# CIN kernel: starting the third layer's weight split and G split inside the last group, with the first w2 pieces placed in the layer-0 weight buffers

A Trainium2 kernel in raw Bass, reviewed for correctness before it was run.

## The reference

~~~python
import numpy as np
import jax
import jax.numpy as jnp
def _softmax(x, axis=-1):
    return jax.nn.softmax(x, axis=axis)
def _gelu(x):
    return jax.nn.gelu(x, approximate=True)
def _silu(x):
    return jax.nn.silu(x)
def _sigmoid(x):
    return jax.nn.sigmoid(x)
def _layernorm(x, axis=-1, eps=1e-05):
    m = jnp.mean(x, axis=axis, keepdims=True)
    v = jnp.var(x, axis=axis, keepdims=True)
    return (x - m) / jnp.sqrt(v + eps)
def _scatter_add(tgt, idx, src, axis=0):
    return tgt.at[idx].add(src)
def _segment_sum(src, seg, n):
    return jax.ops.segment_sum(src, seg, n)
kernel_name = 'mk_rec_standalone_d1_rec_r8_11a73a'
def setup_inputs(seed: int=0):
    np.random.seed(seed)
    _w = jnp.asarray
    def _rec_inputs():
        import jax
        import jax.numpy as jnp
        _rk = jax.random.key(seed)
        r_x = -0.000611745 + 1.00059 * jax.random.normal(jax.random.fold_in(_rk, 1), (512, 39, 16), jnp.float32)
        return r_x
    r_x = _rec_inputs()
    def _L0_rec_setup():
        import jax, jax.numpy as jnp
        import numpy as np
        F0 = 39
        CIN_SIZES = [128, 128, 128]
        B, D = (512, 16)
        def _cin_forward(x, weights, biases):
            x0 = x
            xk = x
            fields = [F0] + CIN_SIZES
            outs = []
            for idx, s in enumerate(CIN_SIZES):
                fk = fields[idx]
                w = weights[idx].reshape(F0, fk, s)
                out = jnp.einsum('bid,bjd,ijs->bsd', x0, xk, w) + biases[idx][None, :, None]
                outs.append(out)
                xk = out
            res = jnp.concatenate(outs[1:], axis=1)
            return jnp.sum(res, axis=-1)
        key = jax.random.key(seed)
        ks = jax.random.split(key, 7)
        fields = [F0] + CIN_SIZES
        inp = {'x': jax.random.normal(ks[0], (B, F0, D), dtype=jnp.float32)}
        for i, s in enumerate(CIN_SIZES):
            m = fields[i] * F0
            inp[f'w{i}'] = jax.random.normal(ks[1 + 2 * i], (m, s), dtype=jnp.float32) * (2.0 / (m + s)) ** 0.5
            inp[f'b{i}'] = jax.random.normal(ks[2 + 2 * i], (s,), dtype=jnp.float32) * 0.02
        return inp
    _L0_rec_all = _L0_rec_setup()
    _L0_rec_in = {k: v for k, v in _L0_rec_all.items() if k in ('w0', 'b0', 'w1', 'b1', 'w2', 'b2')}
    del _L0_rec_all
    return {'r_x': r_x, 'L0_rec_w0': _L0_rec_in['w0'], 'L0_rec_b0': _L0_rec_in['b0'], 'L0_rec_w1': _L0_rec_in['w1'], 'L0_rec_b1': _L0_rec_in['b1'], 'L0_rec_w2': _L0_rec_in['w2'], 'L0_rec_b2': _L0_rec_in['b2']}
def reference(r_x, L0_rec_w0, L0_rec_b0, L0_rec_w1, L0_rec_b1, L0_rec_w2, L0_rec_b2):
    import jax
    import jax.numpy as jnp
    def _L0_rec_ref(x, w0, b0, w1, b1, w2, b2):
        import jax, jax.numpy as jnp
        import numpy as np
        F0 = 39
        CIN_SIZES = [128, 128, 128]
        B, D = (512, 16)
        def _cin_forward(x, weights, biases):
            x0 = x
            xk = x
            fields = [F0] + CIN_SIZES
            outs = []
            for idx, s in enumerate(CIN_SIZES):
                fk = fields[idx]
                w = weights[idx].reshape(F0, fk, s)
                out = jnp.einsum('bid,bjd,ijs->bsd', x0, xk, w) + biases[idx][None, :, None]
                outs.append(out)
                xk = out
            res = jnp.concatenate(outs[1:], axis=1)
            return jnp.sum(res, axis=-1)
        return _cin_forward(x, [w0, w1, w2], [b0, b1, b2])
    y = _L0_rec_ref(r_x, L0_rec_w0, L0_rec_b0, L0_rec_w1, L0_rec_b1, L0_rec_w2, L0_rec_b2)
    return y
_drawn_inputs = setup_inputs
def setup_inputs(seed=0):
    import zlib
    import numpy as np
    out = dict(_drawn_inputs(seed))
    spreads = {}
    factors = {'L0_rec_b0': 3.951}
    for name, (base, spread) in spreads.items():
        noise = np.random.default_rng([zlib.crc32(name.encode()), seed]).standard_normal(out[name].shape)
        drawn = base * np.exp(spread * noise) if base else spread * noise
        out[name] = jnp.asarray(drawn.astype(out[name].dtype))
    for name, factor in factors.items():
        out[name] = (out[name] * factor).astype(out[name].dtype)
    return out
~~~

## The kernel before

This version passed the check below.

~~~python
import concourse.bass as bass
from concourse import mybir
from contextlib import ExitStack
B, F, D, S = 512, 39, 16, 128
P = 128
N = B * D
NT = N // P
TG = 4
NG = NT // TG
GN = TG * P
BT = P // D
BG = TG * BT
PG = 2
SHIFTS = F // 2 + 1
SC = P // F
NCH = -(-SHIFTS // SC)
ROWS = [F * min(SC, SHIFTS - SC * c) for c in range(NCH)]
R = F * SC
XB = [(0, 4), (4, NCH)]
QI = 4
NQ = -(-F // QI)
WIDE = [min(QI, F - QI * k) for k in range(NQ)]
GQ = TG * NQ
VQ = [1, 3, 6, 8]
SQ = [0, 2, 4, 5, 7, 9]
NV, NS = len(VQ), len(SQ)
VOPS = QI * NV
ACC, SUM, RAW = 0, QI, 2 * QI
BIAS = RAW + WIDE[SQ[-1]]
SLOTS = BIAS + 1
ADDS = NS - 3
FOLD = 3
GC = F + 1
RING = 3
VBODY, SBODY = NV * TG * PG, NS * TG * PG
PAIRS_U, ROUND_U, SPLIT_U, LAYER0_U, SPACE = -3, 0, 3, 8, 4
def chunk_steps(u0):
    return {(u0 + SPACE * c) % GQ: (c, 1 if u0 + SPACE * c >= 0 else 2) for c in range(NCH)}
def early(u0):
    return [c for c in range(NCH) if u0 + SPACE * c < 0]
H0_ROUND_AT, H0_SPLIT_AT = 34, 36
FOLD_AT = [3, 6, 8]
INTO_G_AT = 1
COPY_G_AT = 4
BLOCKS_AT = 3
SUM_AT = [4, 5, 7]
HB = B // 2
HG = NG // 2
W2S = NCH * GN // 512
GR = 8
LATE = [1, 12]
LATE_COPY = [4, 15]
LATE_FOLD = [1, 3, 5]
W2_ROUND_AT = {4: 0, 8: 1, 9: 2}
W2_SPLIT_AT = {9: 0}
def last_use(index, ring, body):
    bank = index % ring
    same = [j for j in range(index) if j % ring == bank]
    return same[-1] if same else max(j for j in range(body) if j % ring == bank) - body
def build(nc, xt2, xn, w0p, w0q, w1, w2, b0, b1, b2, mask, ident, out):
    f32 = mybir.dt.float32
    f32r = mybir.dt.float32r
    ALU = mybir.AluOpType
    ACT = mybir.ActivationFunctionType
    AX = mybir.AxisListType
    ctx = ExitStack()
    with ctx:
        def sb(name, shape, dt=f32):
            return ctx.enter_context(nc.sbuf_tensor(name, shape, dt))
        def pb(name):
            return ctx.enter_context(nc.psum_tensor(name, [P, 512], f32))
        def sem(name):
            return ctx.enter_context(nc.semaphore(name))
        w0h = sb("w0h", [R, NCH, S], f32r)
        w0l = sb("w0l", [R, NCH, S], f32r)
        wh = sb("wh", [P, F * S], f32r)
        wl = sb("wl", [P, F * S], f32r)
        xa = [sb(f"xa{p}", [R, GN]) for p in range(2)]
        xb = sb("xb", [P, NCH, GN])
        xg = [sb(f"xg{p}", [P, TG, F]) for p in range(2)]
        xs = [sb(f"xs{p}", [P, TG, 2, F]) for p in range(2)]
        zf = [sb(f"zf{p}", [R, GN]) for p in range(2)]
        zh = [sb(f"zh{p}", [P, GN], f32r) for p in range(2)]
        zl = [sb(f"zl{p}", [P, GN], f32r) for p in range(2)]
        h0h = [sb(f"h0h{p}", [P, GN], f32r) for p in range(2)]
        h0l = [sb(f"h0l{p}", [P, GN], f32r) for p in range(2)]
        prod = sb("prod", [P, NS - 1, QI * S])
        slots = [sb(f"slots{p}", [P, SLOTS, S]) for p in range(2)]
        h1 = sb("h1", [P, S])
        h1h = sb("h1h", [P, S], f32r)
        h1l = sb("h1l", [P, S], f32r)
        xblk = [sb(f"xblk{p}", [P, 2, GC, BT], f32r) for p in range(2)]
        gg = [sb(f"gg{p}", [P, GC, BG]) for p in range(2)]
        G = sb("G", [P, NG, GC, BG])
        b0c = sb("b0c", [P, 1])
        b2c = sb("b2c", [P, 1])
        b2d = sb("b2d", [P, 1])
        msk = sb("msk", [P, BT])
        idn = sb("idn", [P, P])
        one = sb("one", [P, 1])
        def staged(rows, g, n):
            return G[0:rows, g:g - (-n // (GC * BG)), :, :].rearrange("p g c b -> p (g c b)")[:, 0:n]
        w0a, w0b, w0f = (staged(R, g, NCH * S).rearrange("p (c s) -> p c s", c=NCH) for g in range(3))
        w1f = staged(P, NG + (-F * S // (GC * BG)), F * S)
        w2f = xb[:, :, :].rearrange("p c n -> p (c n)")
        y1s, y2s = (s[:, :, :].rearrange("p c s -> p (c s)")[:, 0:B] for s in slots)
        osb = prod
        gh = [b[:, n * HB:(n + 1) * HB] for b in (h0h[0], *zh, h0h[1]) for n in range(2)]
        gl = [b[:, n * HB:(n + 1) * HB] for b in (h0l[0], *zl, h0l[1]) for n in range(2)]
        bankv = [pb(f"bankv{n}") for n in range(RING)]
        banks = [pb(f"banks{n}") for n in range(RING)]
        bankh = pb("bankh")
        bankg = pb("bankg")
        s_const = sem("const_loaded")
        s_w0in = sem("w0_loaded")
        s_w1in = [sem(f"w1_loaded{k}") for k in range(0, NQ, 2)]
        s_w2in = [sem(f"w2_loaded{n}") for n in range(2)]
        s_x = [sem(f"x_loaded{p}") for p in range(2)]
        s_xp = [sem(f"x_pairs_loaded{n}") for n in range(len(XB))]
        s_w0 = sem("w0_split")
        s_wh = sem("w_rounded")
        s_wl = sem("w_split")
        s_wv = sem("w2_rounded_by_vector")
        s_b2 = sem("b2_scaled")
        s_z = sem("pairs_made")
        s_zh = sem("pairs_rounded")
        s_zl = sem("pairs_split")
        s_l0 = sem("pairs_used")
        s_h0h = sem("h0_rounded")
        s_h0l = sem("h0_split")
        s_t = sem("quad_ready")
        s_v = sem("products_added")
        s_s = sem("quad_multiplied")
        s_q = sem("products_summed")
        s_f = sem("tile_folded")
        s_xs = sem("x_split")
        s_xk = sem("blocks_ready")
        s_mk = sem("constants_ready")
        s_g = sem("g_ready")
        s_ge = sem("g_copied")
        s_gs = [sem(f"g_stored{p}") for p in range(2)]
        s_gh = sem("g_rounded")
        s_gl = sem("g_split")
        s_gp = sem("g_split_by_gpsimd")
        s_gu = sem("g_used")
        s_yc = sem("y_halves_copied")
        s_yt = sem("y_turned")
        s_yo = sem("y_copied")
        s_out = sem("y_stored")
        block = ctx.enter_context(nc.Block())
        def bodies(eng, body):
            body(0, True, False)
            with eng.Fori(1, NG // PG - 1) as r:
                body(r, False, False)
            body(NG // PG - 1, False, True)
        def turns(r):
            for p in range(PG):
                for q in range(TG):
                    g = r * PG + p
                    yield g, p, q, g * TG + q, p * TG + q
        def columns(k):
            return slice(QI * S * k, QI * S * k + S * WIDE[k])
        def w2_staged(k):
            c = columns(k)
            c0 = c.start if k < W2S else c.start - W2S * 512
            return w2f[:, c0:c0 + c.stop - c.start]
        def half(ap):
            return ap.rearrange("p (g b) -> p g b", b=BG)
        def by_gpsimd(m):
            return m >= F and m % 6 == 0
        def earlier_by_gpsimd(m):
            return sum(by_gpsimd(n) for n in range(m))
        def w1_pair(k):
            return slice(QI * S * k, columns(min(k + 1, NQ - 1)).stop)
        @block.sync
        def _(sp):
            def load_pairs(col, p, n):
                x0 = xt2[0:F, bass.ds(col, GN)]
                lo, hi = XB[n]
                for s in range(SC):
                    if n == 0:
                        sp.dma_start(xa[p][s * F:(s + 1) * F, :], x0).then_inc(s_xp[n], 16)
                    m = min(hi, -(-(SHIFTS - s) // SC)) - lo
                    sp.dma_start(xb[s * F:(s + 1) * F, lo:lo + m, :],
                                 bass.AP(x0.tensor, x0.offset + (s + SC * lo) * N, [[N, F], [SC * N, m], [1, GN]])
                                 ).then_inc(s_xp[n], 16)
            def load_columns(tile, p):
                sp.dma_start(xg[p][:, :, :], xn[:, bass.ds(tile, TG), :]).then_inc(s_x[p], 16)
            load_pairs(0, 0, 0)
            load_pairs(0, 0, 1)
            load_columns(0, 0)
            for n, (lo, hi) in enumerate(XB):
                sp.wait_ge(s_z, hi)
                load_pairs(GN, 1, n)
            load_columns(TG, 1)
            def body(r, first, last):
                for p in range(PG):
                    g = r * PG + p
                    col, tile, before = (v if isinstance(v, int) else sp.snap(v)
                                         for v in ((g + 2) * GN, (g + 1) * TG, g - 1))
                    if not (first and p == 0):
                        if first:
                            sp.wait_ge(s_wl, NQ)
                        sp.wait_ge(s_ge, g * TG)
                        sp.dma_start(G[:, bass.ds(before, 1), :, :], gg[1 - p][:, :, :]).then_inc(s_gs[1 - p], 16)
                        if not (last and p == PG - 1):
                            load_columns(tile, 1 - p)
                    if not last:
                        for n, (lo, hi) in enumerate(XB):
                            sp.wait_ge(s_z, (g + 1) * NCH + hi)
                            load_pairs(col, p, n)
                    elif p == 0:
                        sp.wait_ge(s_z, NG * NCH)
                        sp.dma_start(w2f[:, 0:W2S * 512], w2[:, 0:W2S * 512]).then_inc(s_w2in[0], 16)
            bodies(sp, body)
            sp.wait_ge(s_wl, NQ + NQ - W2S)
            sp.dma_start(w2f[:, 0:F * S - W2S * 512], w2[:, W2S * 512:F * S]).then_inc(s_w2in[1], 16)
            sp.wait_ge(s_ge, NT)
            sp.dma_start(G[:, NG - 1:NG, :, :], gg[(NG - 1) % 2][:, :, :]).then_inc(s_gs[(NG - 1) % 2], 16)
            for bt in range(B // P):
                sp.wait_ge(s_yo, bt + 1)
                sp.dma_start(out[bt * P:(bt + 1) * P, :], osb[:, bt, 0:2 * S]).then_inc(s_out, 16)
            sp.wait_ge(s_out, 16 * (B // P))
        @block.scalar
        def _(act):
            act.dma_start(w0a, w0p).then_inc(s_w0in, 16)
            act.dma_start(w0b, w0q).then_inc(s_w0in, 16)
            act.dma_start(b0c[:, :], b0).then_inc(s_const, 16)
            act.dma_start(b2c[:, :], b2).then_inc(s_const, 16)
            for p in range(2):
                act.dma_start(slots[p][:, BIAS, :], b1.partition_broadcast(P)).then_inc(s_const, 16)
            act.dma_start(msk[:, :], mask).then_inc(s_const, 16)
            act.dma_start(idn[:, :], ident).then_inc(s_const, 16)
            for k in range(0, NQ, 2):
                act.dma_start(w1f[:, w1_pair(k)], w1[:, w1_pair(k)]).then_inc(s_w1in[k // 2], 16)
            def round_pairs(g, c, p):
                e = (p + c) % 2
                act.wait_ge(s_z, g * NCH + (c + 1))
                if not (isinstance(g, int) and g == 0 and c < 2):
                    act.wait_ge(s_l0, g * NCH + (c - 1))
                nc.scalar.activation(zh[e][0:ROWS[c], :], zf[e][0:ROWS[c], :], ACT.Copy).then_inc(s_zh, 1)
            def round_h0(g, p):
                act.wait_ge(s_l0, (g + 1) * NCH)
                nc.scalar.activation(h0h[p][:, :], bankh[:, :], ACT.Identity,
                                     bias=b0c[:, 0:1]).then_inc(s_h0h, 1)
            def copy_g(t, ti):
                q, p = ti % TG, ti // TG % 2
                act.wait_ge(s_g, t + 1)
                nc.scalar.activation(gg[p][:, :, q * BT:(q + 1) * BT],
                                     bankg[:, 0:GC * BT].rearrange("p (c b) -> p c b", b=BT),
                                     ACT.Copy).then_inc(s_ge, 1)
            def round_w1(k):
                act.wait_ge(s_w1in[k // 2], 16)
                nc.scalar.activation(wh[:, columns(k)], w1f[:, columns(k)], ACT.Copy).then_inc(s_wh, 1)
            act.wait_ge(s_mk, 3)
            nc.scalar.activation(b2d[:, :], one[:, :], ACT.Identity).then_inc(s_b2, 1)
            act.wait_ge(s_w0, 1)
            nc.scalar.activation(w0h[:, :, :], w0f, ACT.Copy).then_inc(s_w0, 1)
            for c in range(NCH):
                round_pairs(0, c, 0)
                if c >= NCH - 3:
                    round_w1(c - (NCH - 3))
            act.wait_ge(s_const, 16 * 6)
            round_h0(0, 0)
            for k in range(3, NQ):
                round_w1(k)
            for c in early(ROUND_U):
                round_pairs(1, c, 1)
            act.wait_ge(s_b2, 1)
            nc.scalar.mul(b2d[:, :], b2c[:, :], float(D)).then_inc(s_b2, 1)
            def round_w2(k):
                act.wait_ge(s_t, NG * GQ - NQ + k + 1)
                act.wait_ge(s_w2in[k >= W2S], 16)
                nc.scalar.activation(wh[:, columns(k)], w2_staged(k), ACT.Copy).then_inc(s_wh, 1)
            def body(r, first, last):
                for g, p, q, t, ti in turns(r):
                    if q == 0:
                        act.wait_ge(s_x[p], (r + 1) * 16)
                    for k in range(NQ):
                        u = q * NQ + k
                        if k in SQ:
                            n = SQ.index(k)
                            act.wait_ge(s_t, g * GQ + (u + 1))
                            if n == 0 and not (first and ti == 0):
                                act.wait_ge(s_v, t * VOPS + (QI - VOPS))
                            elif n < NS - 1 and not (first and ti == 0):
                                act.wait_ge(s_q, t * ADDS + (max(n - 1, 1) - ADDS))
                            elif n == NS - 1 and not (first and ti < 2):
                                act.wait_ge(s_f, t * FOLD + (1 - 2 * FOLD))
                            bank = banks[(ti * NS + n) % RING]
                            for m in range(WIDE[k]):
                                i = QI * k + m
                                to = prod[:, n, m * S:(m + 1) * S] if n < NS - 1 else slots[ti % 2][:, RAW + m, :]
                                a = nc.scalar.activation(to, bank[:, m * S:(m + 1) * S], ACT.Copy,
                                                         scale=xg[p][:, q, i:i + 1])
                            a.then_inc(s_s, 1)
                        c, ahead = chunk_steps(ROUND_U).get(u, (0, 0))
                        if ahead and not (last and p + ahead >= PG):
                            round_pairs(g + ahead, c, (p + ahead) % 2)
                        if u == H0_ROUND_AT and not (last and p == PG - 1):
                            round_h0(g + 1, 1 - p)
                        if last and ti == TG * PG - 1 and W2_ROUND_AT.get(k, 1) % 2 == 0:
                            round_w2(W2_ROUND_AT[k])
                        if k == COPY_G_AT and not (first and ti < 2):
                            if q == 2 and not first:
                                act.wait_ge(s_gs[p], r * 16)
                            copy_g(t - 2, (ti - 2) % (TG * PG))
            bodies(act, body)
            for h in range(2):
                act.wait_ge(s_gs[0], 16 * (h + 1) * HG // 2)
                act.wait_ge(s_gs[1], 16 * (h + 1) * HG // 2)
                for i in range(F):
                    m = h * F + i
                    if h == 0 and i % (2 * QI) == QI and i // QI + 3 < NQ:
                        round_w2(i // QI + 3)
                    if m >= GR:
                        act.wait_ge(s_gu, m - GR + 1)
                    nc.scalar.activation(half(gh[m % GR]), G[:, h * HG:(h + 1) * HG, i, :],
                                         ACT.Copy).then_inc(s_gh, 1)
                    if h == 0 and i in LATE_COPY:
                        t = NT - 2 + LATE_COPY.index(i)
                        copy_g(t, t % (TG * PG))
                    if h == 1 and i == 4:
                        act.wait_ge(s_b2, 2)
                        act.wait_ge(s_gu, F)
                        act.wait_ge(s_f, NT * FOLD)
                        nc.scalar.activation(half(y1s), G[:, :, F, :], ACT.Copy).then_inc(s_yc, 1)
                        nc.scalar.activation(y2s[:, 0:HB], bankv[0][:, 0:HB], ACT.Identity,
                                             bias=b2d[:, 0:1]).then_inc(s_yc, 1)
            act.wait_ge(s_gu, 2 * F)
            nc.scalar.activation(y2s[:, HB:B], bankv[1][:, 0:HB], ACT.Identity,
                                 bias=b2d[:, 0:1]).then_inc(s_yc, 1)
        @block.vector
        def _(dve):
            def pairs(g, c, p):
                e = (p + c) % 2
                for n, (lo, hi) in enumerate(XB):
                    if c == lo:
                        dve.wait_ge(s_xp[n], (g + 1) * 16 * SC * (2 - n))
                if not (isinstance(g, int) and g == 0 and c < 2):
                    dve.wait_ge(s_zl, g * NCH + (c - 1))
                nc.vector.tensor_tensor(zf[e][0:ROWS[c], :], xa[p][0:ROWS[c], :], xb[0:ROWS[c], c, :],
                                        ALU.mult).then_inc(s_z, 1)
            def split_first(c):
                dve.wait_ge(s_zh, c + 1)
                nc.vector.tensor_tensor(zl[c % 2][0:ROWS[c], :], zf[c % 2][0:ROWS[c], :],
                                        zh[c % 2][0:ROWS[c], :].bitcast(f32), ALU.subtract).then_inc(s_zl, 1)
            def split_h0(g, p):
                dve.wait_ge(s_h0h, g + 1)
                nc.vector.scalar_tensor_tensor(out=h0l[p][:, :], in0=bankh[:, :], scalar=b0c[:, 0:1],
                                               in1=h0h[p][:, :].bitcast(f32), op0=ALU.add,
                                               op1=ALU.subtract).then_inc(s_h0l, 1)
            def fold(t, a, step):
                if step == 0:
                    dve.wait_ge(s_s, (t + 1) * NS)
                    dve.wait_ge(s_q, (t + 1) * ADDS)
                    dve.wait_ge(s_v, (t + 1) * VOPS)
                    if not (isinstance(t, int) and t == 0):
                        dve.wait_ge(s_f, t * FOLD)
                    nc.vector.tensor_reduce(h1[:, :], slots[a][:, :, :].rearrange("p c s -> p s c"),
                                            AX.X, ALU.add).then_inc(s_f, 1)
                elif step == 1:
                    dve.wait_ge(s_f, t * FOLD + 1)
                    if not (isinstance(t, int) and t == 0):
                        dve.wait_ge(s_g, t)
                    nc.vector.tensor_copy(h1h[:, :], h1[:, :]).then_inc(s_f, 1)
                else:
                    dve.wait_ge(s_f, t * FOLD + 2)
                    nc.vector.tensor_tensor(h1l[:, :], h1[:, :], h1h[:, :].bitcast(f32),
                                            ALU.subtract).then_inc(s_f, 1)
            dve.wait_ge(s_w0in, 32)
            nc.vector.tensor_tensor(w0f, w0a, w0b, ALU.add).then_inc(s_w0, 1)
            for c in range(NCH):
                pairs(0, c, 0)
                if c >= 1:
                    split_first(c - 1)
            split_first(NCH - 1)
            for k in range(NQ):
                dve.wait_ge(s_wh, k + 1)
                nc.vector.tensor_tensor(wl[:, columns(k)], w1f[:, columns(k)], wh[:, columns(k)].bitcast(f32),
                                        ALU.subtract).then_inc(s_wl, 1)
                if k == 0:
                    dve.wait_ge(s_const, 16 * 6)
                    split_h0(0, 0)
            for c in early(PAIRS_U):
                pairs(1, c, 1)
            def round_w2(k):
                dve.wait_ge(s_t, NG * GQ - NQ + k + 1)
                dve.wait_ge(s_w2in[k >= W2S], 16)
                nc.vector.tensor_copy(wh[:, columns(k)], w2_staged(k)).then_inc(s_wv, 1)
            def body(r, first, last):
                for g, p, q, t, ti in turns(r):
                    a = ti % 2
                    if q == 0:
                        dve.wait_ge(s_x[p], (r + 1) * 16)
                    for k in range(NQ):
                        u = q * NQ + k
                        if k in VQ:
                            n = VQ.index(k)
                            dve.wait_ge(s_t, g * GQ + (u + 1))
                            if n == 0:
                                dve.wait_ge(s_s, t * NS + 1)
                            for m in range(QI):
                                i = QI * k + m
                                if n:
                                    dve.wait_ge(s_v, t * VOPS + (QI * (n - 1) + m + 1))
                                part = slots[a][:, ACC + m, :]
                                nc.vector.scalar_tensor_tensor(
                                    out=part, in0=bankv[(ti * NV + n) % RING][:, m * S:(m + 1) * S],
                                    scalar=xg[p][:, q, i:i + 1],
                                    in1=part if n else prod[:, 0, m * S:(m + 1) * S],
                                    op0=ALU.mult, op1=ALU.add).then_inc(s_v, 1)
                        c, ahead = chunk_steps(PAIRS_U).get(u, (0, 0))
                        if ahead and not (last and p + ahead >= PG):
                            pairs(g + ahead, c, (p + ahead) % 2)
                        if u == H0_SPLIT_AT and not (last and p == PG - 1):
                            split_h0(g + 1, 1 - p)
                        if last and ti == TG * PG - 1 and W2_ROUND_AT.get(k, 0) % 2:
                            round_w2(W2_ROUND_AT[k])
                        if k in FOLD_AT and not (first and ti == 0):
                            fold(t - 1, 1 - a, FOLD_AT.index(k))
            bodies(dve, body)
            for h in range(2):
                for i in range(F):
                    m = h * F + i
                    if h == 0 and i % (2 * QI) == 0 and i // QI + 3 < NQ:
                        round_w2(i // QI + 3)
                    if not by_gpsimd(m):
                        dve.wait_ge(s_gh, m + 1)
                        nc.vector.tensor_tensor(half(gl[m % GR]), G[:, h * HG:(h + 1) * HG, i, :],
                                                half(gh[m % GR]).bitcast(f32), ALU.subtract).then_inc(s_gl, 1)
                    if h == 0 and i in LATE_FOLD:
                        fold(NT - 1, (NT - 1) % 2, LATE_FOLD.index(i))
            for bt in range(B // P):
                dve.wait_ge(s_yt, bt + 1)
                nc.vector.tensor_copy(osb[:, bt, 0:2 * S], banks[bt % 2][:, 0:2 * S]).then_inc(s_yo, 1)
        @block.gpsimd
        def _(pool):
            for p in range(2):
                nc.gpsimd.memset(xblk[p][:, :, :, :].bitcast(f32), 0.0).then_inc(s_mk, 1)
            nc.gpsimd.memset(one[:, :], 1.0).then_inc(s_mk, 1)
            pool.wait_ge(s_w0, 2)
            nc.gpsimd.tensor_tensor(w0l[:, :, :], w0f, w0h[:, :, :].bitcast(f32), ALU.subtract).then_inc(s_w0, 1)
            pool.wait_ge(s_mk, 3)
            pool.wait_ge(s_const, 16 * 6)
            for p in range(2):
                nc.gpsimd.tensor_copy(xblk[p][:, 0, F, :], msk[:, :]).then_inc(s_mk, 1)
            def split_pairs(g, c, p):
                e = (p + c) % 2
                pool.wait_ge(s_zh, g * NCH + (c + 1))
                nc.gpsimd.tensor_tensor(zl[e][0:ROWS[c], :], zf[e][0:ROWS[c], :],
                                        zh[e][0:ROWS[c], :].bitcast(f32), ALU.subtract).then_inc(s_zl, 1)
            for c in early(SPLIT_U):
                split_pairs(1, c, 1)
            def split_w2(k):
                if k % 2:
                    pool.wait_ge(s_wv, k // 2 + 1)
                else:
                    pool.wait_ge(s_wh, NQ + k // 2 + 1)
                nc.gpsimd.tensor_tensor(wl[:, columns(k)], w2_staged(k), wh[:, columns(k)].bitcast(f32),
                                        ALU.subtract).then_inc(s_wl, 1)
            def body(r, first, last):
                for g, p, q, t, ti in turns(r):
                    a = ti % 2
                    sums = slots[a][:, SUM:SUM + QI, :].rearrange("p c s -> p (c s)")
                    if q == 0:
                        pool.wait_ge(s_x[p], (r + 1) * 16)
                        nc.gpsimd.tensor_tensor(xs[p][:, :, 0, :].bitcast(f32r), xg[p][:, :, :],
                                                one[:, :].unsqueeze(2).broadcast_to([P, TG, F]),
                                                ALU.mult).then_inc(s_xs, 1)
                        pool.wait_ge(s_xs, 2 * g + 1)
                        nc.gpsimd.tensor_tensor(xs[p][:, :, 1, :], xg[p][:, :, :], xs[p][:, :, 0, :],
                                                ALU.subtract).then_inc(s_xs, 1)
                        pool.wait_ge(s_xs, 2 * g + 2)
                    for k in range(NQ):
                        u = q * NQ + k
                        if k in SUM_AT:
                            n = SUM_AT.index(k) + 2
                            pool.wait_ge(s_s, t * NS + (n + 1))
                            if n == 2:
                                if not (first and ti < 2):
                                    pool.wait_ge(s_f, t * FOLD + (1 - 2 * FOLD))
                                nc.gpsimd.tensor_tensor(sums, prod[:, 1, :], prod[:, 2, :],
                                                        ALU.add).then_inc(s_q, 1)
                            else:
                                pool.wait_ge(s_q, t * ADDS + (n - 2))
                                nc.gpsimd.tensor_tensor(sums, sums, prod[:, n, :], ALU.add).then_inc(s_q, 1)
                        c, ahead = chunk_steps(SPLIT_U).get(u, (0, 0))
                        if ahead and not (last and p + ahead >= PG):
                            split_pairs(g + ahead, c, (p + ahead) % 2)
                        if last and ti == TG * PG - 1 and k in W2_SPLIT_AT:
                            split_w2(W2_SPLIT_AT[k])
                        if k == BLOCKS_AT:
                            if first and ti < 2:
                                pool.wait_ge(s_mk, 5)
                            else:
                                pool.wait_ge(s_g, t - 1)
                            nc.gpsimd.tensor_tensor(
                                xblk[a][:, :, 0:F, :], xs[p][:, q, :, :].unsqueeze(3).broadcast_to([P, 2, F, BT]),
                                msk[:, :].unsqueeze(1).unsqueeze(1).broadcast_to([P, 2, F, BT]),
                                ALU.mult).then_inc(s_xk, 1)
            bodies(pool, body)
            for k in range(NQ):
                if k not in W2_SPLIT_AT.values():
                    split_w2(k)
            for m in range(F, 2 * F):
                if by_gpsimd(m):
                    pool.wait_ge(s_gh, m + 1)
                    nc.gpsimd.tensor_tensor(half(gl[m % GR]), G[:, HG:NG, m - F, :],
                                            half(gh[m % GR]).bitcast(f32), ALU.subtract).then_inc(s_gp, 1)
        @block.tensor
        def _(pe):
            def product(o, ah, al, bh, bl, start=True, stop=True):
                nc.tensor.matmul(o, ah, bh, start=start, stop=False)
                nc.tensor.matmul(o, ah, bl, start=False, stop=False)
                return nc.tensor.matmul(o, al, bh, start=False, stop=stop)
            def layer0(g, c, p):
                n, e = ROWS[c], (p + c) % 2
                pe.wait_ge(s_zl, g * NCH + (c + 1))
                product(bankh[:, :], w0h[0:n, c, :], w0l[0:n, c, :], zh[e][0:n, :], zl[e][0:n, :],
                        start=(c == 0), stop=(c == NCH - 1)).then_inc(s_l0, 1)
            def into_g(t, a):
                pe.wait_ge(s_f, (t + 1) * FOLD)
                pe.wait_ge(s_xk, t + 1)
                if not (isinstance(t, int) and t == 0):
                    pe.wait_ge(s_ge, t)
                product(bankg[:, 0:GC * BT], h1h[:, :], h1l[:, :],
                        xblk[a][:, 0, :, :].rearrange("p c b -> p (c b)"),
                        xblk[a][:, 1, :, :].rearrange("p c b -> p (c b)")).then_inc(s_g, 1)
            pe.wait_ge(s_w0, 3)
            for c in range(NCH):
                layer0(0, c, 0)
            def body(r, first, last):
                for g, p, q, t, ti in turns(r):
                    for k in range(NQ):
                        u = q * NQ + k
                        if u == 0:
                            pe.wait_ge(s_h0l, g + 1)
                        if first and ti == 0:
                            pe.wait_ge(s_wl, k + 1)
                        if k in VQ:
                            index = ti * NV + VQ.index(k)
                            before = last_use(index, RING, VBODY)
                            if not (first and before < 0):
                                pe.wait_ge(s_v, t * VOPS + QI * (before + 1 - ti * NV))
                            bank = bankv[index % RING]
                        else:
                            index = ti * NS + SQ.index(k)
                            before = last_use(index, RING, SBODY)
                            if not (first and before < 0):
                                pe.wait_ge(s_s, t * NS + (before + 1 - ti * NS))
                            bank = banks[index % RING]
                        columns_q = slice(q * P, (q + 1) * P)
                        product(bank[:, 0:S * WIDE[k]], h0h[p][:, columns_q], h0l[p][:, columns_q],
                                wh[:, columns(k)], wl[:, columns(k)]).then_inc(s_t, 1)
                        c, ahead = chunk_steps(LAYER0_U).get(u, (0, 0))
                        if ahead and not (last and p + ahead >= PG):
                            if c == 0:
                                pe.wait_ge(s_h0l, g + 1)
                            layer0(g + ahead, c, (p + ahead) % 2)
                        if k == INTO_G_AT and not (first and ti < 2):
                            into_g(t - 2, ti % 2)
            bodies(pe, body)
            for h in range(2):
                for i in range(F):
                    m = h * F + i
                    if h == 0 and i % QI == 0:
                        pe.wait_ge(s_wl, NQ + i // QI + 1)
                    if by_gpsimd(m):
                        pe.wait_ge(s_gp, earlier_by_gpsimd(m) + 1)
                    else:
                        pe.wait_ge(s_gl, m - earlier_by_gpsimd(m) + 1)
                    product(bankv[h][:, 0:HB], wh[:, i * S:(i + 1) * S], wl[:, i * S:(i + 1) * S],
                            gh[m % GR], gl[m % GR], start=(i == 0), stop=(i == F - 1)).then_inc(s_gu, 1)
                    if h == 0 and i in LATE:
                        t = NT - 2 + LATE.index(i)
                        into_g(t, t % 2)
            for bt in range(B // P):
                if bt == 0:
                    pe.wait_ge(s_yc, 2)
                if bt * P == HB:
                    pe.wait_ge(s_yc, 3)
                if bt >= 2:
                    pe.wait_ge(s_yo, bt - 1)
                nc.tensor.transpose(banks[bt % 2][:, 0:S], y1s[:, bt * P:(bt + 1) * P], idn[:, :])
                nc.tensor.transpose(banks[bt % 2][:, S:2 * S], y2s[:, bt * P:(bt + 1) * P],
                                    idn[:, :]).then_inc(s_yt, 1)
def kernel(r_x, L0_rec_w0, L0_rec_b0, L0_rec_w1, L0_rec_b1, L0_rec_w2, L0_rec_b2):
    import numpy as np
    import concourse.bacc as bacc
    from concourse.bass_utils import run_bass_kernel_spmd
    x = np.asarray(r_x)
    xt = x.transpose(1, 0, 2).reshape(F, N)
    w0 = np.asarray(L0_rec_w0).reshape(F, F, S)
    w0p = np.zeros((R, NCH, S), w0.dtype)
    w0q = np.zeros((R, NCH, S), w0.dtype)
    i = np.arange(F)
    for k in range(SHIFTS):
        c, r = divmod(k, SC)
        w0p[r * F:(r + 1) * F, c] = w0[i, (i + k) % F]
        if k:
            w0q[r * F:(r + 1) * F, c] = w0[(i + k) % F, i]
    arrays = {
        "xt2": np.concatenate([xt, xt[:SC * NCH]], axis=0),
        "xn": x.reshape(NT, BT, F, D).transpose(1, 3, 0, 2).reshape(P, NT, F),
        "w0p": w0p,
        "w0q": w0q,
        "w1": np.asarray(L0_rec_w1).reshape(F, S, S).transpose(1, 0, 2).reshape(S, F * S),
        "w2": np.asarray(L0_rec_w2).reshape(F, S, S).transpose(1, 0, 2).reshape(S, F * S),
        "b0": np.asarray(L0_rec_b0).reshape(S, 1),
        "b1": np.asarray(L0_rec_b1).reshape(S),
        "b2": np.asarray(L0_rec_b2).reshape(S, 1),
        "mask": np.kron(np.eye(BT, dtype=np.float32), np.ones((D, 1), np.float32)),
        "ident": np.eye(P, dtype=np.float32),
    }
    nc = bacc.Bacc("TRN2", target_bir_lowering=False, num_devices=1)
    ins, args = {}, []
    for name, a in arrays.items():
        ins[f"in_{name}"] = np.ascontiguousarray(a)
        args.append(nc.dram_tensor(f"in_{name}", a.shape, mybir.dt.from_np(a.dtype), kind="ExternalInput").ap())
    args.append(nc.dram_tensor("out_y", (B, 2 * S), mybir.dt.float32, kind="ExternalOutput").ap())
    build(nc, *args)
    r = run_bass_kernel_spmd(nc, [ins], core_ids=[0])
    return r.results[0]["out_y"]
~~~

## The change

The change overlaps the start of the third layer with the last group of the second. w2 is re-cut into ten pieces. The first two are rounded and split into `w0h`/`w0l`, which are idle after the last layer-0 product, so they need not wait for `wh`/`wl` to fall free. The first six G columns are likewise rounded and split during group 15, in the idle halves of `h0h[0]`, `zh`, `h0l[0]` and `zl`. The final products can then begin as soon as the last quad has been multiplied.

~~~diff
--- before.py
+++ after.py
@@ -45,15 +45,22 @@
 BLOCKS_AT = 3
 SUM_AT = [4, 5, 7]
 HB = B // 2
 HG = NG // 2
-W2S = NCH * GN // 512
+W2P = [0, QI, NCH] + list(range(NCH + QI, F, QI)) + [F]
+W2N = len(W2P) - 1
+W2E = 2
+W2S = max(k for k in range(W2N) if S * W2P[k] <= NCH * GN)
+W2F = min(k for k in range(W2N) if W2P[k] >= F - W2P[W2S])
 GR = 8
 LATE = [1, 12]
 LATE_COPY = [4, 15]
 LATE_FOLD = [1, 3, 5]
-W2_ROUND_AT = {4: 0, 8: 1, 9: 2}
-W2_SPLIT_AT = {9: 0}
+W2_ROUND_U = {8: 0, 13: 1, 37: 3, 38: 2}
+W2_SPLIT_U = {13: 0, 17: 1}
+G_ROUND_U = {0: 0, 1: 1, 4: 2, 5: 3, 12: 4, 16: 5}
+G_SPLIT_U = {5: 0, 6: 1, 9: 2, 10: 3, 17: 4, 21: 5}
+W2_ROUND_I = {6: 4, 9: 5, 14: 6, 17: 7, 22: 8, 25: 9}
 def last_use(index, ring, body):
     bank = index % ring
     same = [j for j in range(index) if j % ring == bank]
     return same[-1] if same else max(j for j in range(body) if j % ring == bank) - body
@@ -70,10 +77,10 @@
         def pb(name):
             return ctx.enter_context(nc.psum_tensor(name, [P, 512], f32))
         def sem(name):
             return ctx.enter_context(nc.semaphore(name))
-        w0h = sb("w0h", [R, NCH, S], f32r)
-        w0l = sb("w0l", [R, NCH, S], f32r)
+        w0h = sb("w0h", [P, NCH, S], f32r)
+        w0l = sb("w0l", [P, NCH, S], f32r)
         wh = sb("wh", [P, F * S], f32r)
         wl = sb("wl", [P, F * S], f32r)
         xa = [sb(f"xa{p}", [R, GN]) for p in range(2)]
         xb = sb("xb", [P, NCH, GN])
@@ -160,11 +167,17 @@
                     yield g, p, q, g * TG + q, p * TG + q
         def columns(k):
             return slice(QI * S * k, QI * S * k + S * WIDE[k])
         def w2_staged(k):
-            c = columns(k)
-            c0 = c.start if k < W2S else c.start - W2S * 512
-            return w2f[:, c0:c0 + c.stop - c.start]
+            lo, hi = (S * (i - (k >= W2S) * W2P[W2S]) for i in W2P[k:k + 2])
+            return w2f[:, lo:hi]
+        def w2_split(k):
+            c = slice(S * W2P[k], S * W2P[k + 1])
+            if k < W2E:
+                return tuple(w[:, :, :].rearrange("p c s -> p (c s)")[:, c] for w in (w0h, w0l))
+            return wh[:, c], wl[:, c]
+        def last_quad(k):
+            return (NT - 1) * NQ + (W2P[k + 1] - 1) // QI + 1
         def half(ap):
             return ap.rearrange("p (g b) -> p g b", b=BG)
         def by_gpsimd(m):
             return m >= F and m % 6 == 0
@@ -210,12 +223,12 @@
                             sp.wait_ge(s_z, (g + 1) * NCH + hi)
                             load_pairs(col, p, n)
                     elif p == 0:
                         sp.wait_ge(s_z, NG * NCH)
-                        sp.dma_start(w2f[:, 0:W2S * 512], w2[:, 0:W2S * 512]).then_inc(s_w2in[0], 16)
+                        sp.dma_start(w2f[:, 0:S * W2P[W2S]], w2[:, 0:S * W2P[W2S]]).then_inc(s_w2in[0], 16)
             bodies(sp, body)
-            sp.wait_ge(s_wl, NQ + NQ - W2S)
-            sp.dma_start(w2f[:, 0:F * S - W2S * 512], w2[:, W2S * 512:F * S]).then_inc(s_w2in[1], 16)
+            sp.wait_ge(s_wl, NQ + W2F)
+            sp.dma_start(w2f[:, 0:S * (F - W2P[W2S])], w2[:, S * W2P[W2S]:S * F]).then_inc(s_w2in[1], 16)
             sp.wait_ge(s_ge, NT)
             sp.dma_start(G[:, NG - 1:NG, :, :], gg[(NG - 1) % 2][:, :, :]).then_inc(s_gs[(NG - 1) % 2], 16)
             for bt in range(B // P):
                 sp.wait_ge(s_yo, bt + 1)
@@ -268,11 +281,23 @@
                 round_pairs(1, c, 1)
             act.wait_ge(s_b2, 1)
             nc.scalar.mul(b2d[:, :], b2c[:, :], float(D)).then_inc(s_b2, 1)
             def round_w2(k):
-                act.wait_ge(s_t, NG * GQ - NQ + k + 1)
+                if k >= W2E:
+                    act.wait_ge(s_t, last_quad(k))
+                else:
+                    act.wait_ge(s_l0, NG * NCH)
                 act.wait_ge(s_w2in[k >= W2S], 16)
-                nc.scalar.activation(wh[:, columns(k)], w2_staged(k), ACT.Copy).then_inc(s_wh, 1)
+                nc.scalar.activation(w2_split(k)[0], w2_staged(k), ACT.Copy).then_inc(s_wh, 1)
+            def round_g(m):
+                h, i = m // F, m % F
+                if i == 0:
+                    act.wait_ge(s_gs[0], 16 * (h + 1) * HG // 2)
+                    act.wait_ge(s_gs[1], 16 * (h + 1) * HG // 2)
+                if m >= GR:
+                    act.wait_ge(s_gu, m - GR + 1)
+                nc.scalar.activation(half(gh[m % GR]), G[:, h * HG:(h + 1) * HG, i, :],
+                                     ACT.Copy).then_inc(s_gh, 1)
             def body(r, first, last):
                 for g, p, q, t, ti in turns(r):
                     if q == 0:
                         act.wait_ge(s_x[p], (r + 1) * 16)
@@ -298,26 +323,23 @@
                         if ahead and not (last and p + ahead >= PG):
                             round_pairs(g + ahead, c, (p + ahead) % 2)
                         if u == H0_ROUND_AT and not (last and p == PG - 1):
                             round_h0(g + 1, 1 - p)
-                        if last and ti == TG * PG - 1 and W2_ROUND_AT.get(k, 1) % 2 == 0:
-                            round_w2(W2_ROUND_AT[k])
+                        if last and p == PG - 1 and W2_ROUND_U.get(u, 1) % 2 == 0:
+                            round_w2(W2_ROUND_U[u])
+                        if last and p == PG - 1 and u in G_ROUND_U:
+                            round_g(G_ROUND_U[u])
                         if k == COPY_G_AT and not (first and ti < 2):
                             if q == 2 and not first:
                                 act.wait_ge(s_gs[p], r * 16)
                             copy_g(t - 2, (ti - 2) % (TG * PG))
             bodies(act, body)
             for h in range(2):
-                act.wait_ge(s_gs[0], 16 * (h + 1) * HG // 2)
-                act.wait_ge(s_gs[1], 16 * (h + 1) * HG // 2)
                 for i in range(F):
-                    m = h * F + i
-                    if h == 0 and i % (2 * QI) == QI and i // QI + 3 < NQ:
-                        round_w2(i // QI + 3)
-                    if m >= GR:
-                        act.wait_ge(s_gu, m - GR + 1)
-                    nc.scalar.activation(half(gh[m % GR]), G[:, h * HG:(h + 1) * HG, i, :],
-                                         ACT.Copy).then_inc(s_gh, 1)
+                    if h == 0 and W2_ROUND_I.get(i, 1) % 2 == 0:
+                        round_w2(W2_ROUND_I[i])
+                    if h * F + i not in G_ROUND_U.values():
+                        round_g(h * F + i)
                     if h == 0 and i in LATE_COPY:
                         t = NT - 2 + LATE_COPY.index(i)
                         copy_g(t, t % (TG * PG))
                     if h == 1 and i == 4:
@@ -384,11 +406,19 @@
                     split_h0(0, 0)
             for c in early(PAIRS_U):
                 pairs(1, c, 1)
             def round_w2(k):
-                dve.wait_ge(s_t, NG * GQ - NQ + k + 1)
+                if k >= W2E:
+                    dve.wait_ge(s_t, last_quad(k))
+                else:
+                    dve.wait_ge(s_l0, NG * NCH)
                 dve.wait_ge(s_w2in[k >= W2S], 16)
-                nc.vector.tensor_copy(wh[:, columns(k)], w2_staged(k)).then_inc(s_wv, 1)
+                nc.vector.tensor_copy(w2_split(k)[0], w2_staged(k)).then_inc(s_wv, 1)
+            def split_g(m):
+                h, i = m // F, m % F
+                dve.wait_ge(s_gh, m + 1)
+                nc.vector.tensor_tensor(half(gl[m % GR]), G[:, h * HG:(h + 1) * HG, i, :],
+                                        half(gh[m % GR]).bitcast(f32), ALU.subtract).then_inc(s_gl, 1)
             def body(r, first, last):
                 for g, p, q, t, ti in turns(r):
                     a = ti % 2
                     if q == 0:
@@ -414,22 +444,22 @@
                         if ahead and not (last and p + ahead >= PG):
                             pairs(g + ahead, c, (p + ahead) % 2)
                         if u == H0_SPLIT_AT and not (last and p == PG - 1):
                             split_h0(g + 1, 1 - p)
-                        if last and ti == TG * PG - 1 and W2_ROUND_AT.get(k, 0) % 2:
-                            round_w2(W2_ROUND_AT[k])
+                        if last and p == PG - 1 and W2_ROUND_U.get(u, 0) % 2:
+                            round_w2(W2_ROUND_U[u])
+                        if last and p == PG - 1 and u in G_SPLIT_U:
+                            split_g(G_SPLIT_U[u])
                         if k in FOLD_AT and not (first and ti == 0):
                             fold(t - 1, 1 - a, FOLD_AT.index(k))
             bodies(dve, body)
             for h in range(2):
                 for i in range(F):
                     m = h * F + i
-                    if h == 0 and i % (2 * QI) == 0 and i // QI + 3 < NQ:
-                        round_w2(i // QI + 3)
-                    if not by_gpsimd(m):
-                        dve.wait_ge(s_gh, m + 1)
-                        nc.vector.tensor_tensor(half(gl[m % GR]), G[:, h * HG:(h + 1) * HG, i, :],
-                                                half(gh[m % GR]).bitcast(f32), ALU.subtract).then_inc(s_gl, 1)
+                    if h == 0 and W2_ROUND_I.get(i, 0) % 2:
+                        round_w2(W2_ROUND_I[i])
+                    if m not in G_SPLIT_U.values() and not by_gpsimd(m):
+                        split_g(m)
                     if h == 0 and i in LATE_FOLD:
                         fold(NT - 1, (NT - 1) % 2, LATE_FOLD.index(i))
             for bt in range(B // P):
                 dve.wait_ge(s_yt, bt + 1)
@@ -456,10 +486,10 @@
                 if k % 2:
                     pool.wait_ge(s_wv, k // 2 + 1)
                 else:
                     pool.wait_ge(s_wh, NQ + k // 2 + 1)
-                nc.gpsimd.tensor_tensor(wl[:, columns(k)], w2_staged(k), wh[:, columns(k)].bitcast(f32),
-                                        ALU.subtract).then_inc(s_wl, 1)
+                rounded, rest = w2_split(k)
+                nc.gpsimd.tensor_tensor(rest, w2_staged(k), rounded.bitcast(f32), ALU.subtract).then_inc(s_wl, 1)
             def body(r, first, last):
                 for g, p, q, t, ti in turns(r):
                     a = ti % 2
                     sums = slots[a][:, SUM:SUM + QI, :].rearrange("p c s -> p (c s)")
@@ -487,10 +517,10 @@
                                 nc.gpsimd.tensor_tensor(sums, sums, prod[:, n, :], ALU.add).then_inc(s_q, 1)
                         c, ahead = chunk_steps(SPLIT_U).get(u, (0, 0))
                         if ahead and not (last and p + ahead >= PG):
                             split_pairs(g + ahead, c, (p + ahead) % 2)
-                        if last and ti == TG * PG - 1 and k in W2_SPLIT_AT:
-                            split_w2(W2_SPLIT_AT[k])
+                        if last and p == PG - 1 and u in W2_SPLIT_U:
+                            split_w2(W2_SPLIT_U[u])
                         if k == BLOCKS_AT:
                             if first and ti < 2:
                                 pool.wait_ge(s_mk, 5)
                             else:
@@ -499,10 +529,10 @@
                                 xblk[a][:, :, 0:F, :], xs[p][:, q, :, :].unsqueeze(3).broadcast_to([P, 2, F, BT]),
                                 msk[:, :].unsqueeze(1).unsqueeze(1).broadcast_to([P, 2, F, BT]),
                                 ALU.mult).then_inc(s_xk, 1)
             bodies(pool, body)
-            for k in range(NQ):
-                if k not in W2_SPLIT_AT.values():
+            for k in range(W2N):
+                if k not in W2_SPLIT_U.values():
                     split_w2(k)
             for m in range(F, 2 * F):
                 if by_gpsimd(m):
                     pool.wait_ge(s_gh, m + 1)
@@ -563,15 +593,17 @@
             bodies(pe, body)
             for h in range(2):
                 for i in range(F):
                     m = h * F + i
-                    if h == 0 and i % QI == 0:
-                        pe.wait_ge(s_wl, NQ + i // QI + 1)
+                    part = sum(i >= start for start in W2P) - 1
+                    if h == 0 and i == W2P[part]:
+                        pe.wait_ge(s_wl, NQ + part + 1)
                     if by_gpsimd(m):
                         pe.wait_ge(s_gp, earlier_by_gpsimd(m) + 1)
                     else:
                         pe.wait_ge(s_gl, m - earlier_by_gpsimd(m) + 1)
-                    product(bankv[h][:, 0:HB], wh[:, i * S:(i + 1) * S], wl[:, i * S:(i + 1) * S],
+                    rounded, rest = (w[:, (i - W2P[part]) * S:(i - W2P[part] + 1) * S] for w in w2_split(part))
+                    product(bankv[h][:, 0:HB], rounded, rest,
                             gh[m % GR], gl[m % GR], start=(i == 0), stop=(i == F - 1)).then_inc(s_gu, 1)
                     if h == 0 and i in LATE:
                         t = NT - 2 + LATE.index(i)
                         into_g(t, t % 2)
~~~

## The check

The check is the build for the chip, then a run in the instruction-level simulator with its race detector on. The run must end, and the outputs must be finite and agree with the reference within bounds. The ways it can end:

A. it passes
B. a data race: two accesses to the same memory (SBUF, PSUM or DRAM) that nothing orders, a PSUM bank conflict among them
C. a semaphore race: a wait that different increments can meet, or an increment or clear that is not ordered with a wait and can change what the wait sees
D. deadlock or hang: instructions wait on each other for ever, whether the build finds the cycle, the simulator stops, or the run times out
E. NaN or inf turns up in an output or on the way
F. wrong values: finite, but they differ from the reference by more than the check allows
G. a read of memory that was never written or still holds another tile's data, or an access out of bounds
H. the build refuses the kernel: no space, an operand or instruction that the hardware rules do not allow, or a check of the builder such as low-precision accumulation
I. the chip stops the program with an error

## The review, before the run

**Layer-0 weight buffers (least trusted).** `w0h` and `w0l` grow from `[R, NCH, S]` to `[P, NCH, S]`, that is from 117 to 128 partitions. Their first writers are not in the diff:
- `nc.scalar.activation(w0h[:, :, :], w0f, ACT.Copy)`
- `nc.gpsimd.tensor_tensor(w0l[:, :, :], w0f, w0h[:, :, :].bitcast(f32), ALU.subtract)`

`w0f` is still `staged(R, ...)`, so it is `G[0:117, ...]`. The activation now has a [128, 7, 128] output and a [117, 7, 128] input. The subtract mixes 128, 117 and 128 partitions. The Trainium skill's SBUF page says an instruction carries a single active-channel count, so these operands cannot be encoded as written. A shape or partition check should refuse them. If the output's count won instead, rows 117–127 of the staged area would be read before anything wrote them. `[0:R]` slices would have kept the old meaning.

**bankv[0] at the start of the final products.** The old PE wait `s_gl >= 1` could only be met after VectorE had left its body. Now `split_g(0)` raises `s_gl` at u=5 of group 15. `s_wl >= 11` is met by the pool split placed at u=13.

In the last tile (ti=7) the vector indices are 28..31, in banks 1, 2, 0, 1. Index 30 (k=6) is in `bankv[0]`. PE's later waits in that tile are `s_v` through index 28, and `s_s` through n=1 (k=7) and n=2 (k=9). None covers VectorE's four reads of index 30. PE then writes `bankv[0][:, 0:HB]` with `start=True` for m=0. Nothing orders that write with those reads, so this is a data race if the build gets through.

**w2 pieces, worked out.** `W2P` = 0, 4, 7, 11, …, 35, 39, giving ten pieces. `W2S` = 7 (27 columns, 3456 of 3584 elements) and `W2F` = 4. The second load needs 12 columns, and pieces 0–3 free 15, so `s_wl >= NQ + W2F` is enough. Pieces 0 and 1 fill exactly 7×128 columns of `w0h`.

**wh/wl reuse.** `last_quad(2)` is 633, the end of quad 2 of tile 63, which covers columns 7–10. `last_quad(9)` is 640. The pool's writes to `wl` follow through `s_wh` or `s_wv`. Safe.

**w0h/w0l reuse.** Both rounders wait for `s_l0 >= 112`, the last layer-0 product. The pool inherits that. Safe.

**Semaphore counts.** ScalarE rounds pieces 0, 2, 4, 6, 8, so `s_wh` goes 11..15. VectorE rounds 1, 3, 5, 7, 9, so `s_wv` goes 1..5. The pool splits 0..9 in order, so `s_wl` goes 11..20. PE's `NQ + part + 1` agrees. `s_gh` and `s_gl` stay in order of m.

**gh/gl reuse.** m=0,1 use `h0h[0]`, after ScalarE's wait for `s_t >= 601`, so group 14 is finished. m=2..5 use `zh`, after `round_h0(15)` waited for `s_l0 >= 112`. m=6,7 use `h0h[1]` after the body's `s_t >= 640`. The `gl` writes inherit this through `s_gh`. Safe.

**G reads.** `round_g(0)` waits for 64 on both `s_gs`, which covers groups 0–7. m=39 waits for 128. Each parity's stores are already serialised before `gg` is written again.

**Deadlock.** The first w2 load is issued in group 14, before its first wait in group 15. The second needs pieces 0–3, whose rounds come no later than u=38. `into_g(62)` and `into_g(63)` still precede `copy_g` at i=4 and i=15. No cycle found.

**Numerics.** The high/low f32r split is unchanged, and piece-relative indexing in `w2_split(part)` gives the right columns.

The partition mismatch comes first because it is met while the program is built, before the simulator can see the bank race.

Chances: A 3%, B 21%, C 1%, D 1%, E 1%, F 2%, G 4%, H 66%, I 1%.

Forecast: H

## The result

The version was refused by the build.

~~~text
AssertionError: activation partition size mismatch: AP[0] has 128 partitions, AP[1] has 117 partitions
  line 654, in kernel: build(nc, *args)
  line 237, in build: @block.scalar
  line 271, in _: nc.scalar.activation(w0h[:, :, :], w0f, ACT.Copy).then_inc(s_w0, 1)
~~~

## The repair

A later version passed the same check. Against the failing version:

~~~diff
--- before.py
+++ after.py
@@ -116,6 +116,7 @@
         gl = [b[:, n * HB:(n + 1) * HB] for b in (h0l[0], *zl, h0l[1]) for n in range(2)]
         bankv = [pb(f"bankv{n}") for n in range(RING)]
         banks = [pb(f"banks{n}") for n in range(RING)]
+        banky = [bankv[(VBODY + h) % RING] for h in range(2)]
         bankh = pb("bankh")
         bankg = pb("bankg")
         s_const = sem("const_loaded")
@@ -268,7 +269,7 @@
             act.wait_ge(s_mk, 3)
             nc.scalar.activation(b2d[:, :], one[:, :], ACT.Identity).then_inc(s_b2, 1)
             act.wait_ge(s_w0, 1)
-            nc.scalar.activation(w0h[:, :, :], w0f, ACT.Copy).then_inc(s_w0, 1)
+            nc.scalar.activation(w0h[0:R, :, :], w0f, ACT.Copy).then_inc(s_w0, 1)
             for c in range(NCH):
                 round_pairs(0, c, 0)
                 if c >= NCH - 3:
@@ -347,10 +348,10 @@
                         act.wait_ge(s_gu, F)
                         act.wait_ge(s_f, NT * FOLD)
                         nc.scalar.activation(half(y1s), G[:, :, F, :], ACT.Copy).then_inc(s_yc, 1)
-                        nc.scalar.activation(y2s[:, 0:HB], bankv[0][:, 0:HB], ACT.Identity,
+                        nc.scalar.activation(y2s[:, 0:HB], banky[0][:, 0:HB], ACT.Identity,
                                              bias=b2d[:, 0:1]).then_inc(s_yc, 1)
             act.wait_ge(s_gu, 2 * F)
-            nc.scalar.activation(y2s[:, HB:B], bankv[1][:, 0:HB], ACT.Identity,
+            nc.scalar.activation(y2s[:, HB:B], banky[1][:, 0:HB], ACT.Identity,
                                  bias=b2d[:, 0:1]).then_inc(s_yc, 1)
         @block.vector
         def _(dve):
@@ -470,7 +471,7 @@
                 nc.gpsimd.memset(xblk[p][:, :, :, :].bitcast(f32), 0.0).then_inc(s_mk, 1)
             nc.gpsimd.memset(one[:, :], 1.0).then_inc(s_mk, 1)
             pool.wait_ge(s_w0, 2)
-            nc.gpsimd.tensor_tensor(w0l[:, :, :], w0f, w0h[:, :, :].bitcast(f32), ALU.subtract).then_inc(s_w0, 1)
+            nc.gpsimd.tensor_tensor(w0l[0:R, :, :], w0f, w0h[0:R, :, :].bitcast(f32), ALU.subtract).then_inc(s_w0, 1)
             pool.wait_ge(s_mk, 3)
             pool.wait_ge(s_const, 16 * 6)
             for p in range(2):
@@ -592,6 +593,7 @@
                             into_g(t - 2, ti % 2)
             bodies(pe, body)
             for h in range(2):
+                pe.wait_ge(s_v, NT * VOPS + QI * (last_use(h + VBODY, RING, VBODY) + 1 - VBODY))
                 for i in range(F):
                     m = h * F + i
                     part = sum(i >= start for start in W2P) - 1
@@ -602,7 +604,7 @@
                     else:
                         pe.wait_ge(s_gl, m - earlier_by_gpsimd(m) + 1)
                     rounded, rest = (w[:, (i - W2P[part]) * S:(i - W2P[part] + 1) * S] for w in w2_split(part))
-                    product(bankv[h][:, 0:HB], rounded, rest,
+                    product(banky[h][:, 0:HB], rounded, rest,
                             gh[m % GR], gl[m % GR], start=(i == 0), stop=(i == F - 1)).then_inc(s_gu, 1)
                     if h == 0 and i in LATE:
                         t = NT - 2 + LATE.index(i)
~~~

## Which parts matter

Each of these was run through the same check:

- only the part of the repair at lines 271 to 271 (from `nc.scalar.activation(w0h[:, :, :], w0f, ACT.Copy).then_inc(s_w0, 1)`) of the failing version: was refused by the build ("AssertionError: tensor_tensor partition size mismatch: AP[0] has 128 partitions, AP[1] has 117 partitions /   line 654, in kernel: build(nc, *args) /   line 467, in build: @block.gpsimd")
- the repair without its part at lines 350 to 353 (from `nc.scalar.activation(y2s[:, 0:HB], bankv[0][:, 0:HB], ACT.Identity,`) of the failing version: failed with a data race ("PsumBankConflict: PSUM bank conflict (core 0): Activation READ(bankv0) and the earlier PE WRITE(bankv0) both use PSUM bank 0, partitions 0-31, and nothing orders them: the earlier instruction is PE instruction #2571 and engine Activation is only synchronized with PE instructions through #2565. Two engines may not access one 2048-byte PSUM bank within the same 32-partition quadrant at the same time, reads included and whether or not their bytes overlap (here partitions 0-127 on PE and 0-127 on Activation): the bank is one single-ported RAM per partition a")
- the repair without its part at lines 473 to 473 (from `nc.gpsimd.tensor_tensor(w0l[:, :, :], w0f, w0h[:, :, :].bitcast(f32), `) of the failing version: was refused by the build ("AssertionError: tensor_tensor partition size mismatch: AP[0] has 128 partitions, AP[1] has 117 partitions /   line 656, in kernel: build(nc, *args) /   line 468, in build: @block.gpsimd")
- the repair without its part at lines 595 to 595 (from `for i in range(F):`) of the failing version: failed with a data race ("PsumBankConflict: PSUM bank conflict (core 0): PE WRITE(bankv2) and the earlier DVE READ(bankv2) both use PSUM bank 2, partitions 0-31, and nothing orders them: the earlier instruction is DVE instruction #1355 and engine PE is only synchronized with DVE instructions through #1351. Two engines may not access one 2048-byte PSUM bank within the same 32-partition quadrant at the same time, reads included and whether or not their bytes overlap (here partitions 0-127 on DVE and 0-127 on PE): the bank is one single-ported RAM per partition and the hardware does")
- the repair without its part at lines 605 to 605 (from `product(bankv[h][:, 0:HB], rounded, rest,`) of the failing version: failed with a data race ("PsumBankConflict: PSUM bank conflict (core 0): DVE READ(bankv0) and the earlier PE WRITE(bankv0) both use PSUM bank 0, partitions 0-31, and nothing orders them: the earlier instruction is PE instruction #2448 and engine DVE is only synchronized with PE instructions through #2433. Two engines may not access one 2048-byte PSUM bank within the same 32-partition quadrant at the same time, reads included and whether or not their bytes overlap (here partitions 0-127 on PE and 0-127 on DVE): the bank is one single-ported RAM per partition and the hardware does ")
- only the part of the repair at lines 119 to 119 (from `bankh = pb("bankh")`) of the failing version: was refused by the build, as before

## Why

**The fault.** The change widens two buffers and leaves their first writers alone. `w0h` and `w0l` become `[P, NCH, S]`, so that the first two w2 pieces, which have 128 rows, can go there later. The staged layer-0 weights stay at `R` rows: `w0f` is one of the views from `staged(R, g, NCH * S)`. With `SC` = 128 // 39 = 3, `R` = 39 × 3 = 117.

`w0h[:, :, :]` used to mean 117 rows and now means 128. The call `nc.scalar.activation(w0h[:, :, :], w0f, ACT.Copy)` therefore has a 128-partition output and a 117-partition input. That is the message: AP[0] has 128 partitions and AP[1] has 117. The scalar block comes before the gpsimd block in the code, so this line is met first.

The subtract into `w0l[:, :, :]` has the same mismatch. Repairing only the activation moves the refusal to that `tensor_tensor`. The whole repair without its gpsimd slices is refused in the same way.

**What removes it.** The `[0:R]` slices restore the old operand shapes. They are a cure. Layer 0 reads only `w0h[0:n, c, :]` and `w0l[0:n, c, :]`, with `n` at most 117. `round_w2` and `split_w2` write all 128 rows before the final products read them.

**The other lines of the repair.** The `banky` lines and the new `s_v` wait have nothing to do with this refusal. They cure a second fault of the same change, which the refusal hid. G columns are now split inside group 15, so PE can start the final products while VectorE still reads the last tile's banks.

The vector products of the last tile have indices 28..31 within the body, in banks 1, 2, 0, 1. PE's last `s_v` wait there is for index 31, whose bank was last used by index 28. Index 29 in bank 2, index 30 in bank 0 and index 31 in bank 1 are left uncovered by it.

- `VBODY` is 32, so `banky` is `bankv[2]`, then `bankv[0]`.
- For h = 0 the new wait asks for 64 × 16 + 4 × (29 + 1 − 32) = 1016 increments, which covers index 29. For h = 1 it asks for 1020, which covers index 30.
- Without the wait, the run reports PE's write of bankv2 against an earlier VectorE read.
- With the wait but the product still in `bankv[h]`, the run reports PE and VectorE on bankv0. The count 1016 stops short of index 30's reads.
- Without the `banky` names in the ScalarE copies, ScalarE reads bankv0 for the first half of y. The second half is now accumulating there, and the run reports that conflict.

**Not settled.** The failing version with only the `[0:R]` slices added was not run. By the code it would race on bankv0, and the run with the product left in `bankv[h]` is the nearest evidence. Keeping `bankv[h]` with a wait of 1020 before h = 0 might also serve; not run. Whether the h = 1 wait is needed by itself was not tested.

## On a chip

The refused program never reaches a chip. By the Trainium skill's SBUF page an engine instruction carries a single active-channel count, so a 128-row output with a 117-row input cannot be expressed. The bank conflict behind it could do harm: the skill's PSUM page says that such accesses, made at the same time, raise `PSUM_COLLISION` and that colliding reads mostly get wrong data.

## The review in hindsight

The review was right in cause and letter. The deciding step was to look for writers of the widened buffers outside the diff: "Their first writers are not in the diff", followed by "`w0f` is still `staged(R, ...)`". That gave 128 against 117 for both instructions, and it named the `[0:R]` slices that the repair uses.

The bank analysis also held. It counted indices 28..31 into banks 1, 2, 0, 1 and found that PE's `s_v` waits reach only index 28. Two of the runs without parts of the repair report conflicts between PE and VectorE, on bankv2 and on bankv0, that fit this count. Placing the build check before the simulator settled the order of the two faults. No real flaw shows in the steps that decided it.

## What to carry to other kernels

When a buffer is widened for a second use, find every full slice `[:, ...]` of it in the unchanged code. Each one silently grows, so check that the other operands of that instruction still fit its new partition count.

When later work is moved forward into the tail of a loop, list the last readers of every PSUM bank that the work writes. Count which of them the waits already passed really cover, since an old wait may have ordered them only by accident. A build refusal can hide such a race, so keep checking past the first fault.
